# A change to a kernel

A Trainium2 kernel in raw Bass. Each change is traced through the code before it is run; then its result is given, and at the end why.

## The inputs

The reference program's inputs, by name, type and shape:

~~~text
L0_attn_x: float32 [8, 512, 128]
L0_attn_Wq: float32 [128, 128]
L0_attn_bq: float32 [128]
L0_attn_Wdown: float32 [128, 32]
L0_attn_bdown: float32 [32]
L0_attn_Wup: float32 [32, 256]
L0_attn_bup: float32 [256]
L0_attn_Wout: float32 [128, 128]
L0_attn_bout: float32 [128]
L0_ffn_w_gate: int32 [384, 128]
L0_ffn_w_up: int32 [384, 128]
L0_ffn_w_down: int32 [128, 384]
L1_attn_hormone_vectors: float32 [2, 64]
L1_attn_norm_w: float32 [128]
L1_attn_in_proj_w: float32 [128, 512]
L1_attn_conv_w: float32 [256, 4]
L1_attn_conv_b: float32 [256]
L1_attn_x_proj_w: float32 [256, 96]
L1_attn_dt_proj_w: float32 [64, 256]
L1_attn_dt_proj_b: float32 [256]
L1_attn_A_log: float32 [256, 16]
L1_attn_D: float32 [256]
L1_attn_out_proj_w: float32 [256, 128]
L1_ffn_Wg: float32 [128, 8]
L1_ffn_Ws1: float32 [128, 256]
L1_ffn_Ws3: float32 [128, 256]
L1_ffn_Ws2: float32 [256, 128]
L1_ffn_We1: float32 [8, 128, 256]
L1_ffn_We3: float32 [8, 128, 256]
L1_ffn_We2: float32 [8, 256, 128]
~~~

## The kernel

This version passes the check below. Parts that the changes do not touch are left out, as marked.

~~~python
from contextlib import ExitStack
import numpy as np
import concourse.bass as bass
from concourse import mybir
F32 = mybir.dt.float32
BF16 = mybir.dt.bfloat16
I32 = mybir.dt.int32
U32 = mybir.dt.uint32
ALU = mybir.AluOpType
ACT = mybir.ActivationFunctionType
AX = mybir.AxisListType
B, T, D = 8, 512, 128
# ... lines 13 to 162 left out
def layer0(nc, outer, left, right, io, moe, ident, norm_w, w_loaded, layer1_loads, hold, first, w, banks, begin):
# ... lines 164 to 505 left out
    def scalar(act):
# ... lines 507 to 552 left out
        def main(layer1):
# ... lines 554 to 560 left out
            for b in range(1, B + 2):
                new, old, pre, last, after = b <= B, 1 < b, b > 2, b == B, b == B + 1
# ... lines 563 to 596 left out
                if old:
# ... lines 598 to 604 left out
                if old:
# ... lines 606 to 608 left out
                if old:
# ... lines 610 to 629 left out
    def vector(dve):
# ... lines 631 to 823 left out
        def main(layer1):
# ... lines 825 to 837 left out
            for b in range(1, B + 2):
                new, old, pre, after = b <= B, 1 < b, b > 2, b == B + 1
# ... lines 840 to 864 left out
                if old:
# ... lines 866 to 875 left out
                if old:
# ... lines 877 to 889 left out
                if old:
# ... lines 891 to 906 left out
    def tensor(pe):
# ... lines 908 to 1036 left out
        def main(layer1):
# ... lines 1038 to 1046 left out
            for b in range(1, B + 2):
                new, old, pre, last, after = b <= B, 1 < b, b > 2, b == B, b == B + 1
# ... lines 1049 to 1054 left out
                if old:
# ... lines 1056 to 1079 left out
                if old:
# ... lines 1081 to 1088 left out
                    turn_scores(b, 1)
                if old:
                    spread_exp(b - 1, 4)
                    spread_exp(b - 1, 5)
                    sum_values(b - 1, 0)
                if new:
                    shift(b, 0)
                if old:
                    spread_exp(b - 1, 6)
                    spread_exp(b - 1, 7)
                if new:
                    shift(b, 1)
                if last:
                    layer1["x_proj"](1, 0)
                if after:
                    layer1["project_u"](2, 1, (2, 3))
                if old:
                    ffn_gate(b - 1, 0)
                    ffn_up(b - 1, 0)
                    spread_exp(b - 1, 8)
                    spread_exp(b - 1, 9)
                    sum_values(b - 1, 1)
                    ffn_gate(b - 1, 1)
                    spread_exp(b - 1, 10)
                    ffn_up(b - 1, 1)
                    if last:
                        layer1["dt_proj"](1, 0)
                    if after:
                        layer1["project_z"](2, 0)
                    spread_exp(b - 1, 11)
                    spread_exp(b - 1, 12)
                    ffn_gate(b - 1, 2)
                    spread_exp(b - 1, 13)
                    sum_values(b - 1, 2)
                    ffn_up(b - 1, 2)
                    if last:
                        layer1["dt_proj"](1, 1)
                    if after:
                        layer1["project_z"](2, 1)
                    spread_exp(b - 1, 14)
                    spread_exp(b - 1, 15)
                if new:
                    sum_exp(b)
                if old:
                    sum_values(b - 1, 3)
                    project_out(b - 1)
                if b + 2 <= B:
                    turn_x(b + 2)
                    latent(b + 2)
                if b == B - 1:
                    pe.wait_ge(w_loaded, 16 * (len(layer1_loads) + 1))
                    pe.wait_ge(begin["tapped"], 1)
                    pe.wait_ge(exp_done.sem, exp_done.at(b))
                    layer1["project_u"](1, 0, range(CONV))
                    layer1["project_u"](1, 1, range(CONV))
        def tail(k):
            if k == 3:
                pre_turn(B, 0)
            if k == 4:
                pre_turn(B, 1)
            if k == 5:
                gate_logits(B)
            if k == 9:
                ranks(1)
        return main, tail
    done = dict(x1=x1_done, scored=scored, route=route, sent=sent, xr_out=xr_out, xt2_out=xt2_out, ht2_out=ht2_out)
    return dict(sync=sync, gpsimd=gpsimd, scalar=scalar, vector=vector, tensor=tensor, done=done)
def layer1(nc, outer, left, right, io, moe, out, ident, w_loaded, n_loads, hold, first, w, banks, begin, before):
    def sb(name, shape, dt=F32):
        return left.enter_context(nc.sbuf_tensor(name, shape, dt))
    def early(name, shape, dt=F32):
        return right.enter_context(nc.sbuf_tensor(name, shape, dt, side="right"))
    def count(name, per, by=1):
        return Count(outer.enter_context(nc.semaphore(name)), per, by)
    NA = 12
    NR = 5
    NX = 6
    NO = 4
    NB = 3
    Q4 = 6
# ... lines 1169 to 1175 stand in the diff
    xt = early("y_xt", [128, 2, T])
    zr = early("zr", [128, ST, T])
    conv = early("conv", [128, 2, ST, T])
    xd = early("xd", [RDT + 2 * N, T])
    dtu = early("dtu", [128, 2, ST, T])
    ez, rz = dtu[:, 0], dtu[:, 1]
    az, wz = conv[:, 0], conv[:, 1]
    rest = wz
    part = early("y_part", [128, ST, 3, T], BF16)
    block_in = early("block_in", [96, NB, 4, T], BF16)
    by_row = slots[:].rearrange("p r c -> p (r c)")
    decays = [early("decays0", [128, 4 * T])[:], early("decays1", [128, 4 * T])[:], by_row[:, 0:4 * T], None, by_row[:, 4 * T:8 * T]]
    def quad(n):
        return n % 3 if n < Q4 else (n - Q4 + 3) % 4
    def home(n):
        return decays[4 if quad(n) == 3 and n >= QS else quad(n)]
    def use(n):
        return sum(quad(m) == quad(n) for m in range(n + 1))
    spread, a_neg, ht, wtap, ur = (first[n] for n in ("spread", "a_neg", "ht", "wtap", "ur"))
    sz, b_rep, c_rep = ([early(f"{n}0", [128, *shape]), None] for n, shape in (("sz", [ST, T]), ("b_rep", [T]), ("c_rep", [T])))
    xr = sb("y_xr", [128, B, TT, D])
    decays[3] = xr[:, B // 2:].rearrange("p b t d -> p (b t d)")
    yt = sb("yt", [128, ST, T])
    wm = sb("wm", [128, NR, 3 * FF1])
    xg = sb("xg", [128, NX, 2, D + 1])
    xgt = sb("xgt", [128, 2, 256])
    hs = sb("hs", [128, NA, T])
    y1 = sb("y1", [128, T])
    sg = sb("sg", [128, 2, T])
    g_in = sb("g_in", [128, 2, T])
    hid = sb("y_hid", [128, 2, T])
    os = sb("os", [128, NO, 2, D])
    u = [first["u0"], sb("u1", [128, ST, T])]
    sz[1], b_rep[1], c_rep[1] = sb("sz1", [128, ST, T]), sb("b_rep1", [128, T]), sb("c_rep1", [128, T])
    p_du, p_misc, p_o, p_g, p_u = (banks[n] for n in ("p_s_du", "p_k_misc", "p_acc_o", "p_a0_g", "p_a1_u"))
    p_y, p_acc = banks["p_eb_y_acc"][:, 0], banks["p_eb_y_acc"][:, 1]
    xr_in = [outer.enter_context(nc.semaphore(f"xr_in{i}")) for i in range(2)]
    xt_in = [count(f"xt_in{i}", 1, 16) for i in range(2)]
    ht_in = [count(f"ht_in{i}", 1, 16) for i in range(2)]
    bc_out = count("bc_out", 1, 16)
    bc_in = count("bc_in", 2, 16)
    (U0, U1, Z0, Z1, XD, DT0, DT1) = range(1, 8)
    prep_full = count("y_prep_full", DT1)
    prep_free = count("y_prep_free", DT1)
    begin["u_taken"] = prep_free
    z_done = count("z_done", 1)
    u_done = count("u_done", 2)
    sp_exp = count("sp_exp", 1)
    sp_one = count("sp_one", 1)
    sp_ln = count("sp_ln", 1)
    sp_step = count("sp_step", 2)
    dt_step = count("dt_step", 4)
    part1 = count("y_part1", 2)
    rest1 = count("y_rest1", 2)
    part2 = count("y_part2", 2)
    part3 = count("y_part3", 2)
    stacked = [count(f"y_stacked{i}", 3 * 4, 16) for i in range(ST)]
    dt_out = [count(f"dt_out{i}", 1, 16) for i in range(ST)]
    decays_in = [count(f"decays_in{i}", 1, 16) for i in range(4)]
    du_full = count("du_full", GROUPS)
    da_done = count("da_done", GROUPS)
    dbu_done = count("dbu_done", GROUPS)
    scanned = count("scanned", GROUPS)
    hc_done = count("hc_done", GROUPS // 2)
    hc_too = count("hc_too", len(BY_VECTOR))
    gathered = count("gathered", GROUPS // 4)
    y1_done = count("y1_done", ST)
    y_done = count("y_done", ST)
    acc_full = count("acc_full", ST)
    res_done = count("res_done", 1)
    g_full = count("g_full", 1)
    g_copied = count("g_copied", 1)
    hid_done = count("y_hid_done", 1)
    u_full = count("u_full", 1)
    half_done = count("half_done", 1)
    down_done = count("down_done", 1)
    wm_in = [count(f"wm_in{i}", 1, 16) for i in range(NR)]
    xg_in = [count(f"xg_in{i}", 1, 16) for i in range(NX)]
    xg_turned = count("xg_turned", 1)
    xg_copied = count("xg_copied", 1)
# ... lines 1256 to 1296 left out
    def sync(sp):
# ... lines 1298 to 1408 left out
        def batch(b, p, old, new, nxt, tail):
# ... lines 1410 to 1443 left out
                    if k in (20, 22, 23):
                        stack(b + 1, 0, (20, 22, 23).index(k))
                    if k in (25, 26, 27):
                        stack(b + 1, 1, k - 25)
                if b == 7 and k in (1, 2, 3, 4):
                    store(k)
                if b == B + 1 and k in (1, 2, 3, 9):
                    store(min(k, 4) + 4)
        def main(tail):
            sp.wait_ge(before["x1"].sem, before["x1"].at(B))
            hold(sp)
            load_decays(1, 2)
            schedule(batch, tail)
            sp.wait_ge(stored, 16 * B)
            for i in range(NO):
                sp.wait_ge(os_out[i].sem, os_out[i].at(2 * NTILE // NO))
        return dict(load_ht=load_ht, load_xt=load_xt, store_bc=store_bc, repeat_bc=repeat_bc, store_dt=store_dt, load_decays=load_decays,
                    stack=stack), main
    def gpsimd(pool):
        start(pool, [dt_step, hc_done, y_done, hid_done])
        def steps(b, p, s):
            if s == 0:
                pool.wait_ge(sp_step.sem, sp_step.at(b))
            pool.wait_ge(dt_out[s].sem, dt_out[s].at(b - 1))
            nc.gpsimd.tensor_tensor(dtu[:, 0, s], ez[:, s], rz[:, s], ALU.add).then_inc(dt_step.sem, 1)
            pool.wait_ge(dt_step.sem, dt_step.at(b, 2 * s + 1))
            if s == 0:
                pool.wait_ge(u_done.sem, u_done.at(b))
            nc.gpsimd.tensor_tensor(dtu[:, 1, s], dtu[:, 0, s], u[p][:, s], ALU.mult).then_inc(dt_step.sem, 1)
        def times_c(b, p, i):
            pool.wait_ge(scanned.sem, scanned.at(b, 2 * i + 2))
            if i == 0:
                pool.wait_ge(bc_in.sem, bc_in.at(b))
            n = (GROUPS * (b - 1) + 2 * i) % NA
            nc.gpsimd.tensor_tensor(hs[:, n:n + 2], hs[:, n:n + 2], c_rep[p][:].unsqueeze(1).to_broadcast([128, 2, T]), ALU.mult)\
                .then_inc(hc_done.sem, 1)
        def hidden(v):
            pool.wait_ge(half_done.sem, half_done.at(v))
            nc.gpsimd.tensor_tensor(hid[:, v % 2], hid[:, v % 2], g_in[:, v % 2], ALU.mult).then_inc(hid_done.sem, 1)
        def gate_y(b, p, s):
            pool.wait_ge(y1_done.sem, y1_done.at(b, s + 1))
            if s == 0:
                pool.wait_ge(acc_full.sem, acc_full.at(b - 1))
                pool.wait_ge(z_done.sem, z_done.at(b))
            nc.gpsimd.tensor_tensor(yt[:, s], y1[:], sz[p][:, s], ALU.mult).then_inc(y_done.sem, 1)
        def send(kk, t):
            if kk == 0 and t == 0:
                pool.wait_ge(before["route"].sem, before["route"].at(2))
                hold(pool)
            if kk == 1 and t == 0:
                pool.wait_ge(sent[0], 16 * GT)
                nc.gpsimd.tensor_copy(slots[:, GT:2 * GT, D], second[:, 1]).then_inc(second_set, 1)
                pool.wait_ge(second_set, 1)
                hold(pool)
            nc.gpsimd.indirect_dma_start(moe["rows"][1], bass.IndirectOffsetOnAxis(ap=position[:, 1, kk, t:t + 1], axis=0),
                                         slots[:, GT + t], None).then_inc(sent[kk], 16)
        def fetch(b, kk, t):
            grp, i = divmod(b - 1, 4)
            if t == 0:
                if kk:
                    pool.wait_ge(brought[b - 1][0], 16 * TT)
                else:
                    pool.wait_ge(xr_in[grp], 16)
                    for n in range(NO):
                        pool.wait_ge(os_out[n].sem, os_out[n].at((grp + 1) * NTILE // NO))
                    if b < B:
                        pool.wait_ge(res_done.sem, res_done.at(b))
                hold(pool)
            nc.gpsimd.indirect_dma_start(xr[:, b - 1, t], None, moe["sums"][grp],
                                         bass.IndirectOffsetOnAxis(ap=position[:, grp, kk, TT * i + t:TT * i + t + 1], axis=0),
                                         compute_op=ALU.add).then_inc(brought[b - 1][kk], 16)
        def batch(b, p, old, new, nxt, tail):
            q = 1 - p
            for k in range(GROUPS):
                if tail:
                    tail(k)
                turn = GROUPS * (b - 1) + k - 14
                if 0 <= turn < 4 * GT and turn % 2 == 0:
                    send(*divmod(turn // 2, GT))
                if nxt and k in (16, 18):
# ... lines 1524 to 1530 stand in the diff
                if old and k == 5:
                    gate_y(b - 1, q, 1)
                if new and k == 21:
                    gate_y(b, p, 0)
                if (b, k) in bring:
                    fetch(*bring[b, k])
        def main(tail):
            schedule(batch, tail)
            for kk in range(2):
                pool.wait_ge(before["sent"][kk], 16 * GT)
                pool.wait_ge(sent[kk], 16 * GT)
        return dict(steps=steps), main
    def scalar(act):
        start(act, [prep_free, z_done, u_done, sp_exp, sp_one, sp_ln, part1, part2, da_done, g_copied, xg_copied, os_done])
        def copy_out(b, n, to, rows=slice(0, 128), func=ACT.Copy, **how):
            act.wait_ge(prep_full.sem, prep_full.at(b, n))
            nc.scalar.activation(to, bank(b, n)[rows, :], func, **how).then_inc(prep_free.sem, 1)
        def convolved(b, s):
            act.wait_ge(u_done.sem, u_done.at(b - 1, s + 1))
            copy_out(b, U0 + s, ur[:, s], func=ACT.Identity, bias=w["conv_b"][:, s:s + 1])
        def gated(b, s):
            act.wait_ge(z_done.sem, z_done.at(b - 1))
            copy_out(b, Z0 + s, zr[:, s])
        def silu_u(b, p):
            act.wait_ge(prep_free.sem, prep_free.at(b, U1))
            act.wait_ge(y1_done.sem, y1_done.at(b - 2))
            for s in range(ST):
                nc.scalar.activation(u[p][:, s], ur[:, s], ACT.Silu).then_inc(u_done.sem, 1)
        def silu_z(b, p):
            act.wait_ge(prep_free.sem, prep_free.at(b, Z1))
            act.wait_ge(y_done.sem, y_done.at(b - 2))
            nc.scalar.activation(sz[p][:], zr[:], ACT.Silu).then_inc(z_done.sem, 1)
        def copy_xd(b):
            act.wait_ge(bc_out.sem, bc_out.at(b - 1))
            copy_out(b, XD, xd[:], slice(0, RDT + 2 * N))
        def dt_in(b, s):
            act.wait_ge(prep_full.sem, prep_full.at(b, DT0 + s))
            if s == 0:
                act.wait_ge(part3.sem, part3.at(b - 1))
            nc.scalar.activation(rz[:, s], p_misc[:], ACT.Relu, bias=w["dt_b"][:, s:s + 1])
            nc.scalar.activation(az[:, s], p_misc[:], ACT.Abs, bias=w["dt_b"][:, s:s + 1]).then_inc(prep_free.sem, 1)
        def exp_z(b):
            act.wait_ge(prep_free.sem, prep_free.at(b, DT1))
            for s in range(ST):
                act.wait_ge(dt_out[s].sem, dt_out[s].at(b - 1))
            nc.scalar.activation(ez, az, ACT.Exp, scale=-1.0).then_inc(sp_exp.sem, 1)
        def one_more(b):
            act.wait_ge(sp_exp.sem, sp_exp.at(b))
            act.wait_ge(part3.sem, part3.at(b - 1))
            nc.scalar.activation(wz, ez, ACT.Copy, bias=1.0).then_inc(sp_one.sem, 1)
        def log_in(b):
            act.wait_ge(sp_one.sem, sp_one.at(b))
            nc.scalar.activation(az, wz, ACT.Ln).then_inc(sp_ln.sem, 1)
        def first_part(b, s):
            act.wait_ge(dt_step.sem, dt_step.at(b, 2 * s + 2))
            act.wait_ge(stacked[s].sem, stacked[s].at(b - 1))
            nc.scalar.activation(part[:, s, 0], dtu[:, 1, s], ACT.Copy).then_inc(part1.sem, 1)
        def second_part(b, s):
            act.wait_ge(rest1.sem, rest1.at(b, s + 1))
            nc.scalar.activation(part[:, s, 1], rest[:, s], ACT.Copy).then_inc(part2.sem, 1)
        def decay(b, k):
            s, j, i = order[k]
            g = 16 * s + 4 * j + i
            n = 8 * (b - 1) + k // 4
            if b == 1 and k == 0:
                act.wait_ge(begin["negated"], 1)
            if k % 4 == 0:
                act.wait_ge(decays_in[quad(n)].sem, decays_in[quad(n)].at(use(n)))
            decay_of = home(n)[:, bass.ts(j, T)]
            nc.scalar.activation(decay_of, decay_of, ACT.Exp, scale=a_neg[:, g:g + 1]).then_inc(da_done.sem, 1)
        def copy_xg(j):
            act.wait_ge(xg_turned.sem, xg_turned.at(j + 1))
            if j >= 2:
                act.wait_ge(u_full.sem, u_full.at(tile_unit[j - 2]))
            nc.scalar.activation(xgt[:, j % 2], p_g[:, 0:256], ACT.Copy).then_inc(xg_copied.sem, 1)
        def copy_g(v, j):
            act.wait_ge(g_full.sem, g_full.at(v))
            act.wait_ge(hid_done.sem, hid_done.at(v - 2))
            nc.scalar.activation(g_in[:, v % 2], p_g[:], ACT.Copy, scale=1.0 / 6.0 if j is None else 1.0)
            nc.scalar.activation(sg[:, v % 2], p_g[:], ACT.Tanh, scale=0.5).then_inc(g_copied.sem, 1)
# ... lines 1611 to 1616 left out
        def batch(b, p, old, new, nxt, tail):
# ... lines 1618 to 1661 left out
    def vector(dve):
# ... lines 1663 to 1715 left out
        def batch(b, p, old, new, nxt, tail):
            q = 1 - p
            for k in range(GROUPS):
# ... lines 1719 to 1721 left out
                if b == B and k % 2 and k // 2 in BY_VECTOR:
# ... lines 1723 to 1727 left out
                if old and k == 4:
                    skip(b - 1, q, 1)
                if old and k == (15 if nxt else 11):
# ... lines 1731 to 1746 left out
    def tensor(pe):
# ... lines 1748 to 1783 left out
        def gather_y(b, q):
            if b == B:
                of_vector = sum(i < 2 * q + 2 for i in BY_VECTOR)
# ... lines 1787 to 1851 left out
        def batch(b, p, old, new, nxt, tail):
            q = 1 - p
            for k in range(GROUPS):
# ... lines 1855 to 1882 left out
                if old and k == 2:
                    gather_y(b - 1, GROUPS // 4 - 1)
                if old and k == (13 if nxt else 9):
# ... lines 1886 to 1942 left out
~~~

## The check

Each version is built for the chip and then run in the instruction-level simulator with its race detector on. The run must end, and the outputs must be finite and agree with the reference within bounds. A version can fail by a data race, a semaphore race, a deadlock, NaN or inf, wrong values, a read of memory that it has not written, or a refusal by the build. The simulator fills memory that was never written with NaN and refuses most reads of bytes that still belong to an earlier tile. The race detector takes semaphore waits and drains, with what follows from them, as order. Queue order serves between TensorE's matmuls and transposes, except in the row-tile case below; on another engine it does not order a compute instruction's write after an earlier compute instruction's read, whatever the distance. It also counts as data races, when nothing orders them, two engines on one PSUM bank and 32-partition quadrant, reads included; two matmuls from different row tiles of one tiling mode into one bank and quadrant; and two Pool instructions in which different Q7 cores both read or both write the same 16 partitions, the cores being counted from each operand's start partition. A wait on an engine's compute instruction covers its earlier compute instructions. Most reads of SBUF or PSUM bytes last written under another tensor's name are refused, padding included.

## Change 1, to the kernel above

~~~diff
--- before.py
+++ after.py
@@ -1169,7 +1169,7 @@
     QS = 30
     AHEAD = 3
     PAIRS = 5
-    BY_VECTOR = (2, 5, 8, 11, 14)
+    BY_VECTOR = (3, 6, 9, 12, 15)
     SEG = GROUPS // ST
     TAPS = {14: (0, (0,)), 16: (0, (1,)), 17: (0, (2,)), 18: (0, (3,)), 20: (1, (0, 1)), 21: (1, (2,)), 22: (1, (3,))}
     shared, position, tile_expert, slots, second = w["shared"], moe["position"], moe["tile_expert"], moe["slots"], moe["second"]
@@ -1524,7 +1524,7 @@
                     steps(b + 1, q, (k - 16) // 2)
                 for _, _, j, v in due(b, k, "hidden"):
                     hidden(v)
-                if old and k == 0:
+                if old and k == 0 and b <= B:
                     times_c(b - 1, q, GROUPS // 2 - 1)
                 if new and k and k % 2 == 0 and not (b == B and k // 2 - 1 in BY_VECTOR):
                     times_c(b, p, k // 2 - 1)
~~~

### Trace

1. Hunks.
 - Hunk 1 changes `BY_VECTOR` from (2, 5, 8, 11, 14) to (3, 6, 9, 12, 15). It touches which pairs of `hs` are multiplied by `c_rep` on VectorE in batch B, the counter `hc_too`, and Pool's skip test on `hc_done`.
 - Hunk 2 adds `b <= B` to Pool's carried call `times_c(b - 1, q, GROUPS // 2 - 1)`. At b = B + 1 = 9 this removes the product of pair 15 of batch 8.

2. Sizes. `n = 8 * (b - 1) + k // 4` numbers quads with eight per batch, so GROUPS = 32 and there are 16 pairs. `times_c` with index i handles groups 2i and 2i+1. `hs` has NA = 12 slots, and batch 8 starts at 32·7 = 224, so slot 224 % 12 = 8.

3. Is every pair of batch 8 multiplied exactly once?
 - Pool runs `if new and k and k % 2 == 0 and not (b == B and k // 2 - 1 in BY_VECTOR)`. k = 2 gives pair 0, k = 16 gives pair 7, k = 30 gives pair 14.
 - At k = 8, 14, 20 and 26 pairs 3, 6, 9 and 12 are skipped. That leaves 11 pairs, 14 among them.
 - Pair 15 could come to Pool only at b = 9, k = 0, which hunk 2 stops.
 - VectorE enters `if b == B and k % 2 and k // 2 in BY_VECTOR` at k = 7, 13, 19, 25 and 31, five times. 11 + 5 = 16.
 Neither a double multiply nor a missed one arises.

4. Does hunk 2 harm earlier batches? At b = 2, k = 0 it calls `times_c(1, q, 15)`, and at b = 8, k = 0 it calls `times_c(7, q, 15)`. Both satisfy b <= 8. Batches 1 to 7 each keep 16 increments of `hc_done`, the constant in `count("hc_done", GROUPS // 2)`.

5. Totals in batch 8. The old Pool work was 10 pairs in the batch plus pair 15 afterwards, so 11 increments. The new work is 11 inside the batch and none afterwards. `hc_too = count("hc_too", len(BY_VECTOR))` stays at 5.

6. Does the reader's prefix count follow? `of_vector = sum(i < 2 * q + 2 for i in BY_VECTOR)` is computed from the tuple.
 - q = 0: 0 by VectorE, 2 by Pool.
 - q = 1: pair 3 counts, giving 1 and 3 (pairs 0, 1, 2).
 - q = 4: pairs 3, 6, 9 are below 10, giving 3 and 7.
 - q = 7: 5 and 11. Pool's eleventh increment is pair 14, VectorE's fifth is pair 15.
 The two wait lines after it are left out; the printed split agrees with both producers at each q.

7. Is pair 15 scanned when VectorE multiplies it at k = 31? The skip index and `of_vector` fix VectorE's pair as k // 2, groups k - 1 and k. The passing version made pair 14 at k = 29 from groups 28 and 29, so scan k had to be issued by that point; otherwise the queue would wait on its own later scan. At k = 31 the same relation gives groups 30 and 31. The scan and the body's waits are left out. The Trainium skill's VectorE page says its DRAIN does not make a same-engine read after write safe, so a wait must stand in that body; only the pair index alters, not the kind of dependence.

8. Can slot reuse make a cycle? Twelve slots are three quads. A scan of quad m reuses quad m - 3, whose last pair is 2m - 5, multiplied on VectorE at k = 4m - 9, before k = 4m. With quad 1's pair 3, VectorE's product is at k = 7 and reuse comes at k = 16. For quad 4 (pair 9), the product is at k = 19 and reuse at k = 28. Pair 15 has no later scan over it. No wait points forward in its own queue.

9. The last gather is `if old and k == 2: gather_y(b - 1, GROUPS // 4 - 1)` at b = 9. VectorE's k = 31 product precedes all its b = 9 work, such as `skip(b - 1, q, 1)` at k = 4, so the tensor queue is fed before the result is needed.

10. Does Pool lose an order it needs? The removed call held `scanned.at(B, 32)`. Pool's next access to this chain is `gate_y(8, q, 1)` at k = 5, which waits `y1_done.at(b, s + 1)` for y1; `sz` was already waited for by `gate_y` s = 0. `fetch` carries `xr_in`, `os_out`, `brought` and, when b < B, `res_done`. None relies on the removed wait by the printed lines.

11. Are `c_rep` and legality sound? Pool still waits `bc_in` at i = 0. VectorE's first product moves later, from k = 5 to k = 7, so its data is no younger. The operands stay in SBUF with the same shape, and no space is added.

12. Weighing. Coverage, counts and queue order agree. The riskiest new access is VectorE's product of pair 15 at k = 31, closed towards TensorE by `of_vector` reaching 5 at q = 7. The remaining doubt is the unseen VectorE body. The forecast is a pass.

Verdict before the run: it passes the check (chance of passing: 90 in 100).

### Result

The version passed the check. It also gave the right result on a Trainium2 chip.

## Why change 1 passed

A near version failed with a data race:

~~~text
RaceCondition: Single-core race (core 0)
READ(hs) without proper synchronization with prior op WRITE(hs) which is DVE instruction #1283, but this READ is only synchronized with DVE instructions through #1282.
Prior Instruction I-8599 : DVE TensorTensor wait:S[scanned]>=320 out=[dt.float32@hs_set+1024:[[6144, 128], [1, 1024]]] in=[dt.float32@hs_set+1024:[[6144, 128], [1, 1024]], dt.float32@c_rep1_set:[[512, 128], [0, 2], [1, 512]]] op=AluOpType.mult  update:S[hc_too]++1
[cut]
~~~

From that version to this one:

~~~diff
--- before.py
+++ after.py
@@ -1525,5 +1525,5 @@
                 for _, _, j, v in due(b, k, "hidden"):
                     hidden(v)
-                if old and k == 0:
+                if old and k == 0 and b <= B:
                     times_c(b - 1, q, GROUPS // 2 - 1)
                 if new and k and k % 2 == 0 and not (b == B and k // 2 - 1 in BY_VECTOR):
~~~

The weak place is pair 15 of batch B. With 15 in `BY_VECTOR`, VectorE multiplies it at k = 31. Pool's skip test covers only `times_c(b, p, k // 2 - 1)`, which reaches pair 14 at k = 30. Pair 15 comes to Pool through the separate carried call at k = 0 of b = 9, and only `if old and k == 0 and b <= B:` stops that call.

The near version lacks `b <= B`, so Pool multiplies pair 15 again in place. `times_c` waits for `scanned`, which covers the scan but not VectorE's product. The message fits: its write is the VectorE product, and offset 1024 over 512-element slots is slot 2, equal to (32·7 + 30) % 12. The reader is likely Pool's `times_c(8, q, 15)`; the message does not name it. It is synchronised only through #1282, one short of #1283.

Even if ordered, a second multiplication by `c_rep` would spoil the values (not run). The guard leaves 11 Pool products and 5 VectorE products, one for each pair. The deciding rule, that a wait must cover the other engine's last write, comes from the message; the double owner comes from the code.

The trace in hindsight. The forecast was right. Step 3 decided it: 11 + 5 = 16, with Pool's pair 15 removed by hunk 2; steps 5 and 6 agree when recounted.

Step 8 is false in general: "whose last pair is 2m - 5, multiplied on VectorE at k = 4m - 9". For m = 5 that is pair 5, absent from the new tuple; Pool multiplies it at k = 12, still before the reuse at k = 20. Its examples, pairs 3 and 9, are right.

Steps 6 and 7 rested on left-out lines: the waits in `gather_y` and VectorE's body. The pass settles both for the simulator, and the chip result was right too.

To carry over. When work on a shared buffer moves between engines through an index tuple, list every call site that can produce each index, including the carried call after the loop's last batch, and check that exactly one engine handles each index in place.
